# A change to a kernel

A Trainium2 kernel in raw Bass. Each change is traced through the code before it is run; then its result is given, and at the end why.

## The inputs

The reference program's inputs, by name, type and shape:

~~~text
L0_attn_x: float32 [32, 512, 256]
L0_attn_Wq: float32 [256, 256]
L0_attn_bq: float32 [256]
L0_attn_Wk: float32 [256, 256]
L0_attn_bk: float32 [256]
L0_attn_Wv: float32 [256, 256]
L0_attn_bv: float32 [256]
L0_attn_Wo: float32 [256, 256]
L0_attn_bo: float32 [256]
L0_ffn_ln_gamma: float32 [256]
L0_ffn_ln_beta: float32 [256]
L0_ffn_fc1_q: int32 [256, 1024]
L0_ffn_fc1_scales: float32 [2, 1024]
L0_ffn_fc1_bias: float32 [1024]
L0_ffn_fc2_q: int32 [1024, 256]
L0_ffn_fc2_scales: float32 [8, 256]
L0_ffn_fc2_bias: float32 [256]
~~~

## The kernel

This version passes the check below. Parts that the changes do not touch are left out, as marked.

~~~python
from contextlib import ExitStack
import concourse.bass as bass
from concourse import mybir
import numpy as np
F32 = mybir.dt.float32
F32R = mybir.dt.float32r
I32 = mybir.dt.int32
ALU = mybir.AluOpType
ACT = mybir.ActivationFunctionType
P = 128
EPS = 1e-5
class Event:
    def __init__(self, sem, per, step=1, early=0):
        self.sem, self.per, self.step, self.early = sem, per, step, early
    def done(self, instruction):
        return instruction.then_inc(self.sem, self.step)
    def value(self, batch, k):
        return (batch + self.early) * (self.per * self.step) + (k + 1) * self.step
class Waiter:
# ... lines 20 to 24 left out
    def need(self, event, shift=0, k=None):
        k = event.per - 1 if k is None else k
        if self.known.get((id(event), shift), -1) >= k:
            return
        self.known[(id(event), shift)] = k
        value = event.value(self.i + shift, k)
        if not isinstance(value, int) or value > 0:
            self.engine.wait_ge(event.sem, value)
def build(nc, x, wq_t, bq, wk_t, bk, wv_t, bv, wo_t, bo, gamma, beta, q1, sc1, b1, q2, sc2, b2, out):
    B, S, D = x.shape
    F = q1.shape[1]
    HEADS = 16
    HD = D // HEADS
    C = S // P
    T = D // P
    HT = HEADS // T
    FT = F // P
    HALF = P // 2
    U = C * T
    PAIRS = HT // 2
    ROWS = 6 * HD
    HV = HT // 2
    G1, G2 = sc1.shape[0], sc2.shape[0]
    SLOTS = 4
    WARM, WARM_BETWEEN = 22, 5
    assert D == 2 * P and S == 4 * P and HD == 16 and G1 == T and G2 == FT
    x_v = x.rearrange("b (c p) d -> b p c d", p=P)
    out_v = out.rearrange("b (c p) d -> b p c d", p=P)
    with ExitStack() as ctx:
        def sb(name, shape, dtype=F32):
            return ctx.enter_context(nc.sbuf_tensor(name, shape, dtype))
        def bank(name):
            return ctx.enter_context(nc.psum_tensor(name, [P, 512], F32))
        def sem(name):
            return ctx.enter_context(nc.semaphore(name))
        w_hi = {n: sb(f"w{n}_hi", [P, T, D], F32R) for n in "qkvo"}
        w_lo = {n: sb(f"w{n}_lo", [P, T, D], F32R) for n in "qkvo"}
        w1_q = sb("w1_q", [P, T, F], F32R)
        w2_hi, w2_lo = sb("w2_hi", [P, FT, D], F32R), sb("w2_lo", [P, FT, D], F32R)
# ... lines 64 to 70 stand in the diff
        bias_qk = sb("bias_qk", [P, 2, T])
        bias_qkm = sb("bias_qkm", [P, 2, T])
        bias_qk1 = sb("bias_qk1", [P, 2, T])
        scale_1 = sb("scale_1", [P, T, FT])
        bias_1 = sb("bias_1", [P, FT])
        beta_w1 = sb("beta_w1", [P, T, FT])
        bias_1in = sb("bias_1in", [P, FT])
        gamma_c, beta_c, bv_c = sb("gamma_c", [P, T]), sb("beta_c", [P, T]), sb("bv_c", [P, T])
        bias_o = sb("bias_o", [P, D])
        bias_2 = sb("bias_2", [P, D])
        x_in = sb("x_in", [P, C, D])
        xb = sb("xb", [P, C, D])
        x_hat = sb("x_hat", [P, C, D])
        xt_hi, xt_lo = sb("xt_hi", [P, T, S], F32R), sb("xt_lo", [P, T, S], F32R)
# ... lines 85 to 96 stand in the diff
        res = sb("res", [P, C, D])
        silu_f = sb("silu_f", [P, SLOTS, S])
        k_hi, k_lo = (silu_f[:, n * T:(n + 1) * T, :] for n in range(2))
        q_hi, q_lo = (tile_[:, :, :].rearrange("p h q -> p (h q)").rearrange("p (t s) -> p t s", t=T) for tile_ in probs)
        s_hi, s_lo = sb("s_hi", [P, FT, S], F32R), sb("s_lo", [P, FT, S], F32R)
        stats1, stats2 = sb("stats1", [P, C, 6]), sb("stats2", [P, C, 6])
        mv1, mv2 = sb("mv1", [P, C, 2]), sb("mv2", [P, C, 2])
        ve1, rstd1 = sb("ve1", [P, C]), sb("rstd1", [P, C])
        ln2_in, ln2_rstd = sb("ln2_in", [P, 2, C]), sb("ln2_rstd", [P, 2, C])
        res_mul, res_add, hn2_add = (sb(n, [P, C]) for n in ("res_mul", "res_add", "hn2_add"))
        stage_qkvo = {n: t for n, t in zip("qkvo", (phi_q, phi_k, k_tok[:, 0:T, :], k_tok[:, T:2 * T, :]))}
        def flat(ap):
            return ap.rearrange("p a n -> p (a n)")
        def by_group(ap):
            return ap.rearrange("p (g n) -> p g n", n=D)
# ... lines 112 to 116 left out
        num = [bank(f"num{t}") for t in range(T)]
# ... lines 118 to 125 left out
        BORROWED = {"v0": state_acc, "kt0": state_acc, "ht1": num[0], "f0a": num[0], "f0b": num[1], "wo1": num[0]}
# ... lines 127 to 132 left out
        def score_before(u, r):
            earlier = [s for s in STEPS[:STEPS.index((u, r))] if SCORES[s] == SCORES[u, r]]
            return earlier[-1] if earlier else None
        def qk_bank(is_q, m):
            return sc[is_q] if m else ring_bank("kq"[is_q] + "0")
        def by_head(ap):
            return flat(ap).rearrange("p (h q) -> p h q", h=HT)
        SCORE_TILES = (*(tile_[:, :, :] for tile_ in probs), by_head(phi_k[:, :, :]), by_head(clip[:, :, :]))
        SCORE_TILE = (0, 1, 0, 1, 0, 2, 1, 3)
        IN_PHI_K, IN_CLIP = (max(u for u in range(U) if SCORE_TILE[u] == n) for n in (2, 3))
        def masked_scores(u):
            return SCORE_TILES[SCORE_TILE[u]]
        def tile_before(u):
            earlier = [v for v in range(u) if SCORE_TILE[v] == SCORE_TILE[u]]
            return earlier[-1] if earlier else None
# ... lines 148 to 156 stand in the diff
            return ring_bank(f"z{n}") if A else sc[n]
        def ring_bank(use):
            return BORROWED[use] if use in BORROWED else ring[RING[use]]
        def ev(name, per, **more):
            return Event(sem(name), per, **more)
        load = ev("load", 1, step=16)
        ln1_st = ev("ln1_st", 1)
        ln1_mv = ev("ln1_mv", 1)
        ln1_ve = ev("ln1_ve", 1)
        ln1_r = ev("ln1_r", 1)
        xhat = ev("xhat", 1)
        e_xb = ev("e_xb", 1)
        xt_pe, xt_h, xt_l = ev("xt_pe", T), ev("xt_h", T), ev("xt_l", T)
        qk_pe, qk_exp, qk_clip, phi = ev("qk_pe", 2 * T), ev("qk_exp", 2 * T), ev("qk_clip", 2 * T), ev("phi", 2 * T)
        v_pe, v_sb = ev("v_pe", C // 2), ev("v_sb", C)
        kt_pe, kt_sb = ev("kt_pe", C // 2), ev("kt_sb", C // 2)
        kcum, qkcum = ev("kcum", T), ev("qkcum", T)
        e_kh, e_kl, e_qh, e_ql = ev("e_kh", T), ev("e_kl", T), ev("e_qh", T), ev("e_ql", T)
        k_out, q_out = ([ev(f"{n}_out{t}", 1, step=16 * 2) for t in range(T)] for n in "kq")
        k_in = [ev(f"k_in{t}", 1, step=16 * 3) for t in range(T)]
        q_in = [ev(f"q_in{t}", 1, step=16 * 6) for t in range(T)]
        sc_pe = ev("sc_pe", U)
        masked = [ev(f"masked{r}", U) for r in range(2)]
# ... lines 180 to 186 stand in the diff
        res_c, ln2_b = ev("res_c", 1), ev("ln2_b", 1)
        x_again = ev("x_again", 1, step=16)
        e_hn2 = ev("e_hn2", C)
        F_ = dict(early=1)
        res_m, e_res = ev("res_m", 1, **F_), ev("e_res", 1, **F_)
        ht_pe, ht_h, ht_l = ev("ht_pe", T, **F_), ev("ht_h", T, **F_), ev("ht_l", T, **F_)
        f_pe = ev("f_pe", T * FT, **F_)
        f_a, f_b = ev("f_a", FT, **F_), ev("f_b", FT, **F_)
        silu, sh, sl = ev("silu", FT, **F_), ev("sh", FT, **F_), ev("sl", FT, **F_)
# ... lines 196 to 201 stand in the diff
        p_split_a, p_split_v, p_v, p_pe = sem("p_split_a"), sem("p_split_v"), sem("p_v"), sem("p_pe")
        LAST_READ = {
            "ht0": (ht_l, 0), "v1": (v_sb, 3), "kt1": (kt_sb, 1), "rb0": (rb_sb, 0),
            "rb1": (rb_sb, 1), "z0": (e_out, 0), "z1": (e_out, 1), "wo0": (e_x1, 0),
            "xt0": (xt_l, 0), "xt1": (xt_l, 1), "k0": (phi, 0), "q0": (phi, 1),
        } | {f"f{j}{ab}": ((f_a, f_b)["ab".index(ab)], j) for j in range(FT) for ab in "ab"}
        def batch_shift(use):
            return -1 if use in FFN_USES else 1 if use in NEXT_USES else 0
        def free_bank(w, use, present):
            if use == "v0":
                w.need(masked[1], -1)
                return
            if use == "kt0":
                w.need(v_sb, 0, 1)
                return
# ... lines 217 to 250 left out
        def pe_projection(e, w, n, m, s, present):
# ... lines 252 to 255 left out
            cols = slice(m * P, (m + 1) * P)
# ... lines 257 to 259 left out
        def pe_tokens(e, w, n, lhs, use, present, event):
            free_bank(w, use, present)
            for h in range(2):
                toks = slice((2 * int(use[-1]) + h) * P, (2 * int(use[-1]) + h + 1) * P)
                last = pe_split3(e, ring_bank(use)[:, h * D:(h + 1) * D], [
                    ((lhs[0][:, t, toks], lhs[1][:, t, toks]), (w_hi[n][:, t, :], w_lo[n][:, t, :])) for t in range(T)])
            event.done(last)
        def pe_transposes(e, w, src, t, use, present, event, chunk_ready=None):
            free_bank(w, use, present)
            for c in range(C):
                if chunk_ready:
                    chunk_ready(c)
                last = e.transpose(ring_bank(use)[:, c * P:(c + 1) * P], src[:, c, t * P:(t + 1) * P], ident[:, :])
            event.done(last)
        def pe_iteration(e, i, A, Fn, N, N2, preparation=None, bias_products=None):
            w = Waiter(e, i)
            present = {u for u in USES if (Fn if u in FFN_USES else N if u in NEXT_USES else A)}
            def first_transposes():
                for n in range(WARM):
                    e.matmul(ring[2][:, 0:P], ident[:, :], ident[:, :], start=True, stop=True)
                for c in range(C):
# ... lines 281 to 284 left out
                    for t in range(T):
                        last = e.transpose(ring_bank(f"xt{t}")[:, c * P:(c + 1) * P], x_hat[:, c, t * P:(t + 1) * P], ident[:, :])
# ... lines 287 to 295 left out
            def fc1(j):
                if not Fn:
                    return
                cols = slice(j * P, (j + 1) * P)
                for t in range(T):
                    w.need(ht_l, -1, t)
                    if not A and j == 0:
                        w.need(attn, -1, 1)
                    elif A:
# ... lines 305 to 311 left out
                    bank_ = ffn_bank(j, t, A)
                    e.matmul(bank_[:, :], w1_q[:, t, cols], gt_hi[:, t, :], start=True, stop=False)
                    f_pe.done(e.matmul(bank_[:, :], w1_q[:, t, cols], gt_lo[:, t, :], start=False, stop=True))
            def fc2(c, shift=-1):
                if not Fn:
                    return
                n, h = divmod(c, 2)
# ... lines 319 to 323 left out
                toks = slice(c * P, (c + 1) * P)
                last = pe_split3(e, ring_bank(f"z{n}")[:, h * D:(h + 1) * D], [
# ... lines 326 to 328 left out
            def fc2_group(j):
# ... lines 330 to 333 left out
                def target(c):
                    return z_bank(c // 2, A)[:, c % 2 * D:(c % 2 + 1) * D]
                for c in range(C):
                    toks = slice(c * P, (c + 1) * P)
                    e.matmul(target(c), s_hi[:, j, toks], w2_hi[:, j, :], start=(j == 0 and c % 2 == 0), stop=False,
                             skip_group_check=True)
                    e.matmul(target(c), s_hi[:, j, toks], w2_lo[:, j, :], start=False, stop=False, skip_group_check=True)
                w.need(sl, -1, j)
                for c in range(C):
                    last = e.matmul(target(c), s_lo[:, j, c * P:(c + 1) * P], w2_hi[:, j, :], start=False,
                                    stop=(j == FT - 1), skip_group_check=True)
                    if j == FT - 1 and c % 2:
                        z_pe.done(last)
            def k_transposes(n):
                w.need(phi, 0, 2)
                free_bank(w, f"kt{n}", present)
                for h in range(2):
                    for t in range(T):
                        c = 2 * n + h
                        last = e.transpose(ring_bank(f"kt{n}")[:, (h * T + t) * P:(h * T + t + 1) * P],
                                           phi_k[:, t, c * P:(c + 1) * P], ident[:, :])
                kt_pe.done(last)
            def scores(u):
                t, c = divmod(u, C)
# ... lines 358 to 360 left out
                toks = slice(c * P, (c + 1) * P)
# ... lines 362 to 374 left out
            def from_state(u):
                t, c = divmod(u, C)
                if c:
                    w.need(snap, 0, t)
                    last = e.matmul(num[t][:, c * P:(c + 1) * P], state[:, t * (C - 1) + c - 1, :],
                                    phi_q[:, t, c * P:(c + 1) * P], start=False, stop=False, skip_group_check=True)
                    if c == C - 1:
                        num_pe.done(last)
            def update_states():
                w.need(kt_sb, 0, 1)
                w.need(v_sb, 0, C - 2)
                for t in range(T):
                    for c in range(C - 1):
                        later = C - 1 - c
                        for pair in range(HT // 2):
                            rows = slice(32 * pair, 32 * pair + 32)
                            last = e.matmul(
                                state_sums(t)[rows, 32 * c:32 * (C - 1)].rearrange("p (n a x) -> p n a x", n=later, a=2),
                                k_tok[:, c, t * P + 32 * pair:t * P + 32 * pair + 32],
                                v_pad[:, c, t * HT // 2 + pair, 0:4:3, :][:, None, :, :].to_broadcast([P, later, 2, HD]),
                                start=(c == 0), stop=True, skip_group_check=True)
                upd_pe.done(last)
            def values(u):
                t, c = divmod(u, C)
# ... lines 399 to 401 left out
                if c == 0 and Fn:
                    w.need(f_b, -1, 0)
                if u == C:
                    w.need(rden, 0)
                for odd in range(2):
                    for pair in range(HT // 2):
                        last = e.matmul(
                            num[t][32 * pair:32 * pair + 32, c * P:(c + 1) * P],
                            v_pad[:, c, t * HT // 2 + pair, 2 * odd:2 * odd + 2, :],
                            masked_scores(u)[:, 2 * pair + odd, :],
                            start=(c == 0 and odd == 0), stop=(odd == 1), skip_group_check=True)
                av_pe.done(last)
            def denominators():
                w.need(qkcum, 0)
                if Fn:
                    w.need(f_b, -1, 0)
                else:
                    w.need(attn, -1, 1)
# ... lines 420 to 440 stand in the diff
                    pe_projection(e, w, "k", m, 1, present)
                    pe_projection(e, w, "q", m, 1, present)
            def project_v(n):
                if A:
                    w.need(xt_l)
                    pe_tokens(e, w, "v", (xt_hi, xt_lo), f"v{n}", present, v_pe)
            def output_projection():
                w.need(at_l)
                for n in range(2):
                    pe_tokens(e, w, "o", (gt_hi, gt_lo), f"wo{n}", present, wo_pe)
            if not A and N:
                first_transposes()
                for n in range(WARM_BETWEEN):
                    e.matmul(num[1][:, 0:P], ident[:, :], ident[:, :], start=True, stop=True)
                preparation()
# ... lines 456 to 459 left out
            if not A:
# ... lines 461 to 467 left out
                    fc2_group(j)
                return
            project_v(0)
            if Fn:
                ffn_in()
            project_v(1)
            scores(0)
            k_transposes(0)
            k_transposes(1)
            fc1(0)
            fc1(1)
            scores(1)
            fc1(2)
            update_states()
            values(0)
# ... lines 483 to 489 stand in the diff
            from_state(1)
            fc1(4)
            scores(4)
            from_state(2)
            spread_reciprocals(0)
            values(3)
            fc1(5)
            from_state(3)
            scores(5)
            fc1(6)
            values(4)
            scores(6)
            spread_reciprocals(1)
            fc1(7)
            scores(7)
# ... lines 505 to 522 left out
        def mask_half(e, w, u, r):
# ... lines 524 to 532 left out
            masked[r].done(e.tensor_tensor(
                half_probs(u, r), score_bank(u, r)[:, :].rearrange("p (h q) -> p h q", h=HV),
                causal[:, None, :].to_broadcast([P, HV, P]), ALU.mult))
        def ve_norm_x(e, w, s):
# ... lines 537 to 546 left out
            ln1_ve.done(e.tensor_scalar(ve1[:, :], mv1[:, :, 1], EPS, None, ALU.add))
        def ve_x_hat(e, w, s, c):
            w.need(ln1_r, s)
            w.need(xt_pe, s - 1)
            last = e.tensor_scalar(x_hat[:, c, :], x_in[:, c, :], mv1[:, c, 0:1], rstd1[:, c:c + 1],
                                   ALU.subtract, ALU.mult)
# ... lines 553 to 556 left out
        def ve_lo(e, w, bank_, hi, lo, t, hi_event, shift, event):
            w.need(hi_event, shift, t)
            event.done(e.tensor_tensor(lo[:, t, :], bank_, hi[:, t, :].bitcast(F32), ALU.subtract))
        def ve_iteration(e, i, A, Fn, N, N2, preparation=(None, None, None)):
            w = Waiter(e, i)
            def features(n, s):
# ... lines 563 to 568 left out
                phi.done(e.scalar_tensor_tensor(
                    out=dst[:, m, :], in0=qk_bank(is_q, m)[:, :], scalar=bias_qk1[:, 1 - is_q, m:m + 1],
                    in1=clip[:, n % 2, :], op0=ALU.add, op1=ALU.max))
# ... lines 572 to 574 left out
            def cumulate(t, s):
                w.need(phi, s, 2 * t)
                w.need(at_h, s - 1, t)
                kcum.done(e.tensor_tensor_scan(qk[:, t, :], ones[:, 0:1].to_broadcast([P, S]), phi_k[:, t, :], 0.0,
                                               ALU.mult, ALU.add))
            def split_lo(t, s):
                w.need(e_qh, s, t)
                w.need(av_pe, s - 1)
                e_ql.done(e.tensor_tensor(q_lo[:, t, :].bitcast(F32R), phi_q[:, t, :], q_hi[:, t, :], ALU.subtract))
            def split_k_lo(t, s):
                w.need(e_kh, s, t)
                e_kl.done(e.tensor_tensor(k_lo[:, t, :].bitcast(F32R), phi_k[:, t, :], k_hi[:, t, :], ALU.subtract))
            def ffn_scaled(j):
# ... lines 588 to 592 left out
                f_a.done(e.tensor_scalar(silu_f[:, j % SLOTS, :], ffn_bank(j, 0, A)[:, :], scale_1[:, 0, j:j + 1],
                                         bias_1[:, j:j + 1], ALU.mult, ALU.add))
            def ffn_sum(j):
                if not Fn:
                    return
                if not A and 0 < j < FT - 1:
# ... lines 599 to 602 left out
                f_b.done(e.scalar_tensor_tensor(out=slot, in0=ffn_bank(j, 1, A)[:, :], scalar=scale_1[:, 1, j:j + 1],
                                                in1=slot, op0=ALU.mult, op1=ALU.add))
                if not A and j == 0:
                    ffn_scaled(1)
            def mask(u):
                if u == 0:
                    for t in range(T):
                        w.need(q_out[t], 0)
                for r in range(2):
                    mask_half(e, w, u, r)
            def snapshots(t):
                w.need(upd_pe, 0)
                ns = slice(t * (C - 1), (t + 1) * (C - 1))
                snap.done(e.tensor_tensor(
                    state[:, ns, :].rearrange("p n (g x) -> p n g x", x=32),
                    state_sums(t).rearrange("p (n x) -> p n x", x=32)[:, :, None, :].to_broadcast([P, C - 1, HT // 2, 32]),
# ... lines 619 to 628 stand in the diff
                attn.done(e.tensor_tensor(qk[:, t, :], num[t][:, :], qk[:, t, :], ALU.mult))
            def final(n, shift=-1, bank_=None):
                w.need(z_pe, shift, n)
                w.need(e_res, shift)
                w.need(store, shift - 1)
                if A and not N:
                    w.need(av_pe, 0, IN_CLIP)
                cs = slice(2 * n, 2 * n + 2)
                e_out.done(e.scalar_tensor_tensor(
                    out=clip[:, n, :], in0=(bank_ or z_bank(n, A))[:, :], scalar=0.5,
                    in1=res[:, cs, :].rearrange("p c d -> p (c d)"), op0=ALU.mult, op1=ALU.add))
            def residual():
                w.need(res_c, -1)
                w.need(e_out, -2)
                for c in range(C):
                    last = e.tensor_scalar(res[:, c, :], x1[:, c, :], res_mul[:, c:c + 1], res_add[:, c:c + 1],
                                           ALU.mult, ALU.add)
                res_m.done(last)
            def ffn_input_lo():
                for t in range(T):
                    w.need(ht_h, -1, t)
                    ht_l.done(e.scalar_tensor_tensor(
                        out=gt_lo[:, t, :], in0=ring_bank(f"ht{t}")[:, :], scalar=gamma_c[:, t:t + 1],
                        in1=gt_hi[:, t, :].bitcast(F32), op0=ALU.mult, op1=ALU.subtract))
            def input_norm():
                if Fn:
# ... lines 655 to 657 left out
            def input_lo():
                for t in range(T):
                    ve_lo(e, w, ring_bank(f"xt{t}")[:, :], xt_hi, xt_lo, t, xt_h, 1, xt_l)
            def attention_lo(t):
                ve_lo(e, w, qk[:, t, :], gt_hi, gt_lo, t, at_h, 0, at_l)
            def attention_sum():
                w.need(e_xb)
                w.need(res_m, -1)
                for n in range(2):
                    w.need(wo_pe, 0, n)
                    cs = slice(2 * n, 2 * n + 2)
                    e_x1.done(e.tensor_tensor(x1[:, cs, :], ring_bank(f"wo{n}")[:, :].rearrange("p (c d) -> p c d", c=2),
                                              xb[:, cs, :], ALU.add))
# ... lines 671 to 679 left out
                e.tensor_scalar(ln2_in[:, 0, :], mv2[:, :, 1], EPS, None, ALU.add)
                ln2_ve.done(e.tensor_scalar(ln2_in[:, 1, :], mv2[:, :, 1], 1.0 + EPS, EPS * EPS, ALU.mult, ALU.add))
            def norm_factors():
                w.need(ln2_r, 0)
                ln2_b.done(e.scalar_tensor_tensor(out=hn2_add[:, :], in0=mv2[:, :, 0], scalar=-1.0, in1=ln2_rstd[:, 1, :],
                                                  op0=ALU.mult, op1=ALU.mult))
                e.tensor_scalar(res_mul[:, :], ln2_rstd[:, 0, :], 1.0, None, ALU.add)
                res_c.done(e.scalar_tensor_tensor(out=res_add[:, :], in0=mv2[:, :, 0], scalar=-1.0, in1=ln2_rstd[:, 0, :],
                                                  op0=ALU.mult, op1=ALU.mult))
            if not A and N:
# ... lines 690 to 705 left out
            if not A:
# ... lines 707 to 717 left out
            if Fn:
# ... lines 719 to 758 left out
            if N and Fn:
                cumulate(1, 1)
            attention_sum()
            if N and not Fn:
# ... lines 763 to 767 left out
            if not Fn:
# ... lines 769 to 773 left out
            if Fn:
                norm_factors()
            if Fn:
# ... lines 777 to 779 left out
            if Fn and N:
                final(1)
        def ac_iteration(e, i, A, Fn, N, N2, preparation=None):
            w = Waiter(e, i)
            def transposed_hi(use, t, pe_event, hi, shift, event):
                w.need(pe_event, shift, t)
                event.done(e.activation(hi[:, t, :], ring_bank(use)[:, :], ACT.Copy))
            def ffn_scaled(j):
                if not (Fn and A):
# ... lines 789 to 794 left out
                f_a.done(e.activation(silu_f[:, j % SLOTS, :], ring_bank(f"f{j}a")[:, :], ACT.Identity,
                                      bias=bias_1[:, j:j + 1], scale=scale_1[:, 0, j:j + 1]))
            def ffn_silu(j):
                if not Fn:
# ... lines 799 to 804 left out
                sh.done(e.activation(s_hi[:, j, :], slot, ACT.Copy))
            def k_split_hi(t, s):
                w.need(sl, s - 2)
                w.need(phi, s, 2 * t)
                e_kh.done(e.activation(k_hi[:, t, :].bitcast(F32R), phi_k[:, t, :], ACT.Copy))
            def q_split_hi(t, s):
                w.need(phi, s, 2 * t + 1)
                w.need(av_pe, s - 1)
                e_qh.done(e.activation(q_hi[:, t, :].bitcast(F32R), phi_q[:, t, :], ACT.Copy))
            def exponentials(t, s):
                for n in (2 * t, 2 * t + 1):
# ... lines 816 to 824 left out
                    qk_clip.done(e.activation(part, qk_bank(is_q, m)[:, :], ACT.Relu,
                                              bias=bias_qkm[:, 1 - is_q, m:m + 1], scale=-1.0))
                    w.need(qk_clip, s, n)
                    qk_exp.done(e.activation(part, part, ACT.Exp, scale=-1.0))
            def values_out(n):
                for c in (2 * n, 2 * n + 1):
# ... lines 831 to 834 left out
                    v_sb.done(e.activation(
                        v_pad[:, c, :, 0:4:3, :],
                        ring_bank(f"v{n}")[:, h * D:(h + 1) * D].rearrange("p (r a x) -> p r a x", a=2, x=HD),
                        ACT.Copy))
            def ffn_norm():
                w.need(ln2_b, -1)
                for c in range(C):
                    e_hn2.done(e.activation(hn2[:, c, :], x1[:, c, :], ACT.Identity, bias=hn2_add[:, c:c + 1],
                                            scale=ln2_rstd[:, 1, c:c + 1]))
            def ffn_input_hi():
                for t in range(T):
                    w.need(wo_pe, -1)
                    w.need(ht_pe, -1, t)
                    ht_h.done(e.activation(gt_hi[:, t, :], ring_bank(f"ht{t}")[:, :], ACT.Copy,
                                           scale=gamma_c[:, t:t + 1]))
            def keys_out(n):
                w.need(kt_pe, 0, n)
# ... lines 852 to 865 stand in the diff
            def input_hi():
                for t in range(T):
                    w.need(v_pe, 0)
                    transposed_hi(f"xt{t}", t, xt_pe, xt_hi, 1, xt_h)
            def attention_hi(t):
                w.need(attn, 0, t)
                w.need(f_pe, -1)
                at_h.done(e.activation(gt_hi[:, t, :], qk[:, t, :], ACT.Copy))
            if Fn:
                e.activation(table_warm[:, 0:1], ones[:, 0:1], ACT.Silu)
                ffn_norm()
                ffn_input_hi()
            if A:
                values_out(0)
                values_out(1)
                keys_out(0)
                keys_out(1)
            ffn_scaled(0)
            ffn_scaled(1)
# ... lines 885 to 896 stand in the diff
                reciprocals_out(0)
            ffn_scaled(5)
            ffn_silu(4)
            ffn_scaled(6)
            ffn_silu(5)
            if A:
                reciprocals_out(1)
            ffn_scaled(7)
            if A:
                attention_hi(0)
            if N:
                input_hi()
            ffn_silu(6)
            ffn_silu(7)
            if N:
# ... lines 912 to 914 left out
            if A:
                attention_hi(1)
            if N:
                q_split_hi(0, 1)
                exponentials(1, 1)
                k_split_hi(1, 1)
                q_split_hi(1, 1)
            if preparation:
                preparation()
        def po_norm(e, w, s):
            w.need(ln1_ve, s)
            w.need(xhat, s - 1)
            ln1_r.done(e.tensor_tensor(rstd1[:, :], ve1[:, :], minus_half[:, 0, :], ALU.pow))
        def po_iteration(e, i, A, Fn, N, N2):
            w = Waiter(e, i)
            def ffn_lo(j):
                if not Fn:
                    return
# ... lines 933 to 941 stand in the diff
                ffn_lo(j)
                if Fn and not A and j in (4, 5):
                    w.need(res_m, -1)
                    for c in (2 * j - 8, 2 * j - 7):
                        last = e.tensor_tensor(res[:, c, :], res[:, c, :], bias_2[:, :], ALU.add)
                    if j == 5:
                        e_res.done(last)
            if Fn and A:
                w.need(res_m, -1)
                e_res.done(e.tensor_tensor(res[:, :, :], res[:, :, :], bias_2[:, None, :].to_broadcast([P, C, D]), ALU.add))
            if N:
                for t in range(T):
                    w.need(kcum, 1, t)
                    w.need(phi, 1, 2 * t + 1)
                    qkcum.done(e.tensor_tensor(qk[:, t, :], qk[:, t, :], phi_q[:, t, :], ALU.mult))
            if A:
# ... lines 958 to 969 left out
        def sp_stack(e, w, t, s):
            w.need(e_kl, s, t)
            for n, part in enumerate((k_hi, k_lo)):
                e.dma_start(k_rows[t, n], part[:, t, :]).then_inc(k_out[t].sem, 16)
            w.need(e_ql, s, t)
            for n, part in enumerate((q_hi, q_lo)):
                e.dma_start(q_rows[t, n], part[:, t, :]).then_inc(q_out[t].sem, 16)
            w.need(k_out[t], s)
            for n, part in enumerate((0, 1, 0)):
                e.dma_start(k_stack[2 * HD * n:2 * HD * (n + 1), t, :, :].bitcast(F32),
                            k_rows[t, part].rearrange("(g r) n -> r g n", g=PAIRS)).then_inc(k_in[t].sem, 16)
            w.need(q_out[t], s)
            for n, part in enumerate((0, 0, 1)):
                for odd in range(2):
                    first = HD * (2 * n + odd)
                    e.dma_start(q_stack[first:first + HD, t, :, odd, :].bitcast(F32),
                                q_rows[t, part].rearrange("(g a r) n -> a r g n", g=PAIRS, a=2)[odd])\
                        .then_inc(q_in[t].sem, 16)
        def sp_iteration(e, i, A, Fn, N, N2, preparation=None):
            w = Waiter(e, i)
            def sp_store(n):
                w.need(e_out, -1, n)
                cs = slice(2 * n, 2 * n + 2)
# ... lines 993 to 998 left out
            if Fn:
# ... lines 1000 to 1004 left out
            if Fn:
                sp_store(1)
        def run(e, iteration, ffn_preparation=None, **first):
            iteration(e, 0, True, False, True, True, **first)
            if ffn_preparation:
                ffn_preparation()
            with e.Fori(1, B - 2) as i:
                iteration(e, i, True, True, True, True)
            iteration(e, B - 2, True, True, True, False)
            iteration(e, B - 1, True, True, False, False)
            iteration(e, B, False, True, False, False)
        def early(e, *events):
            for v in events:
                e.sem_inc(v.sem, v.per * v.step)
# ... lines 1019 to 1025 stand in the diff
            return ap.rearrange("(t p) -> p t", p=P)
        def on_all(ap):
            return ap.rearrange("(a d) -> a d", a=1).to_broadcast([P, D])
        @block.sync
        def _(e):
            e.dma_start(x_in[:, :, :], x_v[0]).then_inc(load.sem, 16)
            src = {"q": wq_t, "k": wk_t, "v": wv_t, "o": wo_t}
            for n in WORDER:
                e.dma_start(stage_of(n), src[n].rearrange("(t p) n -> p t n", p=P)).then_inc(p_wdma[n], 16)
            e.dma_start(bias_o[:, :], on_all(bo)).then_inc(p_dma, 16)
            for t in range(T):
                e.dma_start(w1_i[t], q1[t * P:(t + 1) * P, :]).then_inc(p_wdma["1"], 16)
            early(e, store)
            e.wait_ge(p_const, CONSTS - 1)
            e.wait_ge(p_zero, 1)
            sp_iteration(e, -1, False, False, True, True, lambda: e.wait_ge(p_v, V_W1))
            for n in range(2):
                e.dma_start(w2_i[n], q2[n * F // 2:(n + 1) * F // 2, :].rearrange("(g p) n -> p g n", p=P))\
                    .then_inc(p_wdma["2"], 16)
                e.dma_start(sc2_b[n][:, :, :],
                            sc2[n * FT // 2:(n + 1) * FT // 2, :].rearrange("(a g) n -> a g n", a=1)
                            .to_broadcast([P, FT // 2, D])).then_inc(p_wdma["2"], 16)
# ... lines 1048 to 1057 left out
            e.wait_ge(store.sem, store.value(B - 1, 1))
        @block.scalar
        def _(e):
# ... lines 1061 to 1067 left out
            for n in WORDER:
                e.wait_ge(p_wdma[n], 16)
                e.activation(w_hi[n][:, :, :], stage_of(n), ACT.Copy).then_inc(p_split_a, 1)
# ... lines 1071 to 1073 left out
            e.wait_ge(p_const, CONSTS)
            def weights_2_hi():
                e.wait_ge(p_v, V_W2)
                for n in range(2):
                    e.activation(w2_hi[:, n * FT // 2:(n + 1) * FT // 2, :], w2_f[n][:, :, :], ACT.Copy)\
                        .then_inc(p_split_a, 1)
            run(e, ac_iteration, preparation=weights_2_hi)
        @block.gpsimd
        def _(e):
            for tile_, value in ((ident, 0.0), (head_ones, 1.0), (causal, 1.0), (head_one, 1.0)):
                e.memset(tile_[:], value).then_inc(p_const, 1)
            e.memset(ones[:, :], 1.0).then_inc(p_const, 1)
            e.memset(minus_half[:, :, :], -0.5).then_inc(p_const, 1)
            e.wait_ge(p_const, 6)
            n = 6
            def select(ap, compare, base, pattern, mult, fill):
                nonlocal n
                e.affine_select(out=ap, in_=ap, compare_op=compare, fill=fill, base=base, pattern=pattern,
                                channel_multiplier=mult).then_inc(p_const, 1)
                n += 1
                e.wait_ge(p_const, n)
            select(ident[:, :], ALU.not_equal, 0, [[-1, P]], 1, 1.0)
# ... lines 1096 to 1110 stand in the diff
        def _(e):
            def weights_lo(names):
                for n in names:
                    e.wait_ge(p_split_a, WORDER.index(n) + 1)
                    e.tensor_tensor(w_lo[n][:, :, :], stage_of(n), w_hi[n][:, :, :].bitcast(F32), ALU.subtract)\
                        .then_inc(p_split_v, 1)
            def projections():
                weights_lo("kq")
                e.wait_ge(p_bias, 16 * 2)
                e.tensor_scalar(bias_qk1[:, :, :], bias_qk[:, :, :], 1.0, None, ALU.add).then_inc(p_v, 1)
                e.tensor_scalar(bias_qkm[:, :, :], bias_qk[:, :, :], -1.0, None, ALU.mult).then_inc(p_v, 1)
            e.memset(q_stack[:, 1, :, :, :].bitcast(F32), 0.0).then_inc(p_zero, 1)
            early(e, ht_l, f_b, e_out, res_m)
            ve_norm_x(e, Waiter(e, -1), 1)
            def weights_1():
                weights_lo("vo")
                e.wait_ge(p_wdma["1"], 16 * T)
                for t in range(T):
                    last = e.tensor_scalar(w1_q[:, t, :], w1_i[t], -128.0, None, ALU.add)
                last.then_inc(p_v, 1)
            def weights_2():
                e.wait_ge(xt_pe.sem, xt_pe.value(1, T - 1))
                e.wait_ge(p_wdma["2"], 16 * 4)
                for n in range(2):
                    last = e.scalar_tensor_tensor(out=w2_f[n][:, :, :], in0=w2_i[n], scalar=-128.0,
                                                  in1=sc2_b[n][:, :, :], op0=ALU.add, op1=ALU.mult)
# ... lines 1137 to 1139 left out
            e.tensor_tensor(bias_o[:, :], num[0][:, 0:D], bias_o[:, :], ALU.add).then_inc(p_v, 1)
            e.tensor_scalar(beta_w1[:, :, :], num[0][:, D:D + T * FT].rearrange("p (t j) -> p t j", t=T), 1.0, None,
                            ALU.mult).then_inc(p_v, 1)
            def ffn_preparation():
                e.wait_ge(p_late, 16 * 4)
                e.tensor_scalar(bias_2[:, :], bias_2[:, :], 0.5, None, ALU.mult).then_inc(p_v, 1)
                e.wait_ge(p_v, V_BETA)
                e.tensor_tensor(beta_w1[:, :, :], beta_w1[:, :, :], scale_1[:, :, :], ALU.mult).then_inc(p_v, 1)
                e.wait_ge(p_v, V_BIAS_2 + 1)
                e.tensor_tensor(beta_w1[:, 0, :], beta_w1[:, 0, :], beta_w1[:, 1, :], ALU.add).then_inc(p_v, 1)
                e.wait_ge(p_v, V_BIAS_2 + 2)
                e.tensor_tensor(bias_1[:, :], beta_w1[:, 0, :], bias_1in[:, :], ALU.add).then_inc(p_v, 1)
            def weights_2_lo(n):
                e.wait_ge(p_split_a, len(WORDER) + 1 + n)
                rows = slice(n * FT // 2, (n + 1) * FT // 2)
                e.tensor_tensor(w2_lo[:, rows, :], w2_f[n][:, :, :], w2_hi[:, rows, :].bitcast(F32), ALU.subtract)                    .then_inc(p_split_v, 1)
# ... lines 1156 to 1158 left out
        def _(e):
            e.wait_ge(p_const, 7)
            early(e, ht_pe, f_pe, z_pe)
            def bias_products():
                e.wait_ge(p_dma, 16 * 4)
                for t in range(T):
                    e.matmul(num[0][:, 0:D], bv_c[:, t:t + 1].to_broadcast([P, P]), stage_of("o")[:, t, :],
                                    start=(t == 0), stop=(t == T - 1))
                e.wait_ge(p_v, V_W1)
                for t in range(T):
                    for j in range(FT):
                        n = D + t * FT + j
                        last = e.matmul(num[0][:, n:n + 1], w1_q[:, t, j * P:(j + 1) * P].bitcast(F32),
# ... lines 1172 to 1197 left out
~~~

## The check

Each version is built for the chip and then run in the instruction-level simulator with its race detector on. The run must end, and the outputs must be finite and agree with the reference within bounds. A version can fail by a data race, a semaphore race, a deadlock, NaN or inf, wrong values, a read of memory that it has not written, or a refusal by the build. The simulator fills memory that was never written with NaN and refuses most reads of bytes that still belong to an earlier tile.

## Change 1, to the kernel above

~~~diff
--- before.py
+++ after.py
@@ -64,7 +64,7 @@
         ident = sb("ident", [P, P])
         head_ones = sb("head_ones", [P, P])
         causal = sb("causal", [P, P])
-        head_one = sb("head_one", [P, 32])
+        head_one = sb("head_one", [P, 2, 32])
         ones = sb("ones", [P, 1])
         table_warm = sb("table_warm", [P, 1])
         minus_half = sb("minus_half", [P, 2, C])
@@ -85,12 +85,14 @@
         clip = sb("clip", [P, 2, S])
         phi_q, phi_k = sb("phi_q", [P, T, S]), sb("phi_k", [P, T, S])
         qk = sb("qk", [P, T, S])
-        rden_tok = sb("rden_tok", [P, T, C, HT])
         k_stack, q_stack = sb("k_stack", [ROWS, T, PAIRS, S], F32R), sb("q_stack", [ROWS, T, PAIRS, 2, S], F32R)
         k_tok = sb("k_tok", [P, C, D])
         v_pad = sb("v_pad", [P, C, HT * T // 2, 4, HD])
         probs = [sb(f"probs{n}", [P, HT, P]) for n in range(2)]
-        den_rows = sb("den_rows", [P, 2 * P])
+        rden_full = sb("rden_full", [P, 2, P])
+        rden_parts = sb("rden_parts", [P, 2, P], F32R)
+        spread = sb("spread", [P, 2, P], F32R)
+        row_kind = sb("row_kind", [P, 4, 4])
         gt_hi, gt_lo = sb("gt_hi", [P, T, S], F32R), sb("gt_lo", [P, T, S], F32R)
         x1 = sb("x1", [P, C, D])
         hn2 = x_hat
@@ -148,9 +150,8 @@
         state = k_tok[:, :, :].rearrange("p c (a x) -> p (c a) x", a=2)
         def state_sums(t):
             return state_acc[:, t * (C - 1) * 32:(t + 1) * (C - 1) * 32]
-        def den_tok(t):
-            return num[1][:, 2 * P:4 * P].rearrange("p (x g h) -> p g x h", x=2, h=32)[:, 2 * t:2 * t + 2, :, 0:HT]
         TAIL = ((num[1], num[0]), (state_acc, ring[0]), (ring[1], ring[2]))
+        P_KIND, P_SPREAD = 6, 6 + T * 32 // HT + 1
         def ffn_bank(j, t, A):
             return ring_bank(f"f{j}{'ab'[t]}") if A else TAIL[j % 3][t]
         def z_bank(n, A):
@@ -180,7 +181,8 @@
         upd_pe, snap = ev("upd_pe", 1), ev("snap", T)
         num_pe = ev("num_pe", T)
         av_pe = ev("av_pe", U)
-        den_pe, den_sb, den_tr, rden, rspread, rb_pe, rb_sb = ev("den_pe", 1), ev("den_sb", 1), ev("den_tr", 1), ev("rden", 1), ev("rspread", 1), ev("rb_pe", T), ev("rb_sb", T)
+        den_pe, rden, rden_low, rden_made = ev("den_pe", 1), ev("rden", 1), ev("rden_low", 1), ev("rden_made", 1)
+        rb_pe, rb_sb = ev("rb_pe", T), ev("rb_sb", T)
         attn, at_h, at_l = ev("attn", T), ev("at_h", T), ev("at_l", T)
         wo_pe, e_x1 = ev("wo_pe", C // 2), ev("e_x1", C // 2)
         ln2_st, ln2_mv, ln2_ve, ln2_r = ev("ln2_st", 1), ev("ln2_mv", 1), ev("ln2_ve", 1), ev("ln2_r", 1)
@@ -196,6 +198,7 @@
         z_pe, e_out = ev("z_pe", C // 2, **F_), ev("e_out", C // 2, **F_)
         store = ev("store", 2, step=16, **F_)
         Waiter.idle = sem("idle")
+        p_spread = sem("p_spread")
         p_const, p_bias, p_dma = sem("p_const"), sem("p_bias"), sem("p_dma")
         p_zero, p_late, p_xhat = sem("p_zero"), sem("p_late"), sem("p_xhat")
         p_wdma = {n: sem(f"p_wdma_{n}") for n in ("k", "q", "v", "o", "1", "2")}
@@ -420,21 +423,21 @@
                 for t in range(T):
                     for half in range(2):
                         g = 2 * t + half
-                        last = e.matmul(num[1][32 * g:32 * g + 32, 0:2 * P], head_one[:, :],
-                                        qk[:, t, 2 * P * half:2 * P * (half + 1)], start=True, stop=True,
-                                        skip_group_check=True)
+                        for q in range(2):
+                            c = 2 * half + q
+                            last = e.matmul(num[1][32 * g:32 * g + 32, 0:P], head_one[:, q, :],
+                                            qk[:, t, c * P:(c + 1) * P], start=(q == 0), stop=(q == 1),
+                                            skip_group_check=True)
                 den_pe.done(last)
-            def denominators_back():
-                w.need(den_sb, 0)
-                for x in range(2):
-                    last = e.transpose(num[1][:, (2 + x) * P:(3 + x) * P], den_rows[:, x * P:(x + 1) * P], ident[:, :])
-                den_tr.done(last)
             def spread_reciprocals(t):
-                w.need(rspread, 0)
+                w.need(rden_made, 0)
+                if not Fn:
+                    e.wait_ge(p_spread, P_SPREAD)
                 free_bank(w, f"rb{t}", present)
-                for c in range(C):
-                    last = e.transpose(ring_bank(f"rb{t}")[:, c * P:(c + 1) * P],
-                                       qk[:, t, c * P:(c + 1) * P], ident[:, :])
+                rows = slice(t * 2 * 32, (t + 1) * 2 * 32)
+                for half in range(2):
+                    last = e.matmul(ring_bank(f"rb{t}")[:, half * 2 * P:(half + 1) * 2 * P],
+                                    spread[rows, half, :], rden_parts[rows, :, :].rearrange("p q n -> p (q n)"), start=True, stop=True)
                 rb_pe.done(last)
             def project_kq(m):
                 if N:
@@ -483,7 +486,6 @@
             denominators()
             scores(2)
             fc1(3)
-            denominators_back()
             scores(3)
             values(1)
             values(2)
@@ -619,10 +621,10 @@
                     head_ones[:, :].rearrange("p (g x) -> p g x", x=32)[:, None, :, :].to_broadcast([P, C - 1, HT // 2, 32]),
                     ALU.mult))
             def reciprocals():
-                w.need(den_tr, 0)
-                for t in range(T):
-                    last = e.reciprocal(rden_tok[:, t, :, :].rearrange("p (a x) h -> p a x h", a=2), den_tok(t))
-                rden.done(last)
+                w.need(den_pe, 0)
+                if not Fn:
+                    e.wait_ge(p_spread, P_SPREAD)
+                rden.done(e.reciprocal(rden_full[:, 0, :], num[1][:, 0:P]))
             def attention(t):
                 w.need(rb_sb, 0, t)
                 w.need(num_pe, 0, t)
@@ -852,14 +854,15 @@
                 w.need(num_pe, -1)
                 kt_sb.done(e.activation(k_tok[:, 2 * n:2 * n + 2, :],
                                         ring_bank(f"kt{n}")[:, :].rearrange("p (c d) -> p c d", c=2), ACT.Copy))
-            def denominators_out():
-                w.need(den_pe, 0)
-                den_sb.done(e.activation(den_rows[:, :], num[1][:, 0:2 * P], ACT.Copy))
-            def reciprocals_spread():
+            def reciprocals_low():
                 w.need(rden, 0)
-                rspread.done(e.activation(qk[:, :, :].rearrange("p t (c h x) -> p (t c h) x", c=C, x=HD),
-                                          rden_tok[:, :, :, :].rearrange("p t c h -> p (t c h)")[:, :, None]
-                                          .to_broadcast([P, U * HT, HD]), ACT.Copy))
+                if not Fn:
+                    e.wait_ge(p_spread, P_SPREAD)
+                for q in range(2):
+                    e.activation(rden_parts[:, q, :], rden_full[:, 0, :], ACT.Copy, scale=row_kind[:, 2 + q, 0:1])
+                for q in (1, 0):
+                    last = e.activation(rden_full[:, q, :], rden_full[:, 0, :], ACT.Copy, scale=row_kind[:, q, 0:1])
+                rden_low.done(last)
             def reciprocals_out(t):
                 w.need(rb_pe, 0, t)
                 rb_sb.done(e.activation(qk[:, t, :], ring_bank(f"rb{t}")[:, :], ACT.Copy))
@@ -885,12 +888,10 @@
             ffn_silu(0)
             ffn_scaled(2)
             ffn_silu(1)
-            if A:
-                denominators_out()
             ffn_scaled(3)
             ffn_silu(2)
             if A:
-                reciprocals_spread()
+                reciprocals_low()
             ffn_scaled(4)
             ffn_silu(3)
             if A:
@@ -933,9 +934,14 @@
                 w.need(sh, -1, j)
                 w.need(z_pe, -2)
                 sl.done(e.tensor_tensor(s_lo[:, j, :], silu_f[:, j % SLOTS, :], s_hi[:, j, :].bitcast(F32), ALU.subtract))
+            def reciprocal_parts():
+                w.need(rden_low, 0)
+                rden_made.done(e.tensor_tensor(rden_parts[:, :, :], rden_full[:, :, :], rden_parts[:, :, :].bitcast(F32), ALU.subtract))
             ffn_lo(0)
             ffn_lo(1)
             for j in range(2, FT):
+                if A and j == 3:
+                    reciprocal_parts()
                 if A and j == FT - 2:
                     w.need(x_again, 0)
                     e_xb.done(e.tensor_tensor(xb[:, :, :], xb[:, :, :], bias_o[:, None, :].to_broadcast([P, C, D]), ALU.add))
@@ -1019,7 +1025,7 @@
         block = ctx.enter_context(nc.Block())
         WORDER = "kqvo"
         V_W1, V_BIAS_O, V_BETA, V_W2, V_BIAS_2 = 3, 4, 5, 6, 7
-        CONSTS = 6 + 6 + 1 + 1
+        CONSTS = 6 + 8 + 1 + 1
         def stage_of(n):
             return stage_qkvo[n][:, 0:T, 0:D]
         def per_feature(ap):
@@ -1096,15 +1102,41 @@
             blocks = head_ones[:, :].rearrange("p (h x) -> p h x", x=HD)
             select(blocks, ALU.is_ge, 0, [[-HD, HT], [0, HD]], 1, 0.0)
             select(blocks, ALU.is_ge, HD - 1, [[HD, HT], [0, HD]], -1, 0.0)
-            select(head_one[:, :], ALU.is_ge, 0, [[-HD, 32]], 1, 0.0)
-            select(head_one[:, :], ALU.is_ge, HD - 1, [[HD, 32]], -1, 0.0)
+            heads = head_one[:, :, :].rearrange("p q (d h) -> p (q d) h", h=HT)
+            select(heads, ALU.is_ge, 0, [[0, 64 // HT], [-HD, HT]], 1, 0.0)
+            select(heads, ALU.is_ge, HD - 1, [[0, 64 // HT], [HD, HT]], -1, 0.0)
+            select(head_one[:, 0, :], ALU.is_ge, 2 * HT - 1, [[-1, 32]], 0, 0.0)
+            select(head_one[:, 1, :], ALU.is_ge, -2 * HT, [[1, 32]], 0, 0.0)
             select(causal[:, :], ALU.is_ge, 0, [[1, P]], -1, 0.0)
             e.memset(q_stack[:, 0, :, :, :].bitcast(F32), 0.0).then_inc(p_const, 1)
             early(e, e_res, sl)
             po_norm(e, Waiter(e, -1), 1)
+            def reciprocal_rows(e):
+                kinds = row_kind[:, :, :].rearrange("p (k q) g -> p k q g", k=2)
+                ones_at = rden_full[:, :, :].rearrange("p a (h x) -> p a h x", x=HD)
+                e.memset(row_kind[:, :, :], 1.0).then_inc(p_spread, 1)
+                e.memset(rden_full[:, :, :], 0.0).then_inc(p_spread, 1)
+                e.wait_ge(p_spread, 2)
+                e.affine_select(out=kinds, in_=kinds, compare_op=ALU.is_ge, fill=0.0, base=0,
+                                pattern=[[-HT, 2], [-2 * HT, 2], [-32, 4]], channel_multiplier=1).then_inc(p_spread, 1)
+                e.wait_ge(p_spread, 3)
+                e.affine_select(out=kinds, in_=kinds, compare_op=ALU.is_ge, fill=0.0, base=2 * HT - 1,
+                                pattern=[[0, 2], [2 * HT, 2], [32, 4]], channel_multiplier=-1).then_inc(p_spread, 1)
+                e.wait_ge(p_spread, 4)
+                e.tensor_tensor(row_kind[:, :, 0:2], row_kind[:, :, 0:2], row_kind[:, :, 2:4], ALU.add).then_inc(p_spread, 1)
+                e.wait_ge(p_spread, 5)
+                e.tensor_tensor(row_kind[:, :, 0:1], row_kind[:, :, 0:1], row_kind[:, :, 1:2], ALU.add).then_inc(p_spread, 1)
+                for n in range(T * 32 // HT):
+                    t, d = divmod(n, 32 // HT)
+                    e.wait_ge(p_spread, P_KIND + n)
+                    e.affine_select(out=ones_at, in_=ones_at, compare_op=ALU.not_equal, fill=1.0, base=-(64 * t + HT * d),
+                                    pattern=[[-32, 2], [-1, HT], [0, HD]], channel_multiplier=1).then_inc(p_spread, 1)
+                e.wait_ge(p_spread, P_SPREAD - 1)
+                e.tensor_tensor(spread[:, :, :], rden_full[:, :, :], rden_full[:, :, :], ALU.mult).then_inc(p_spread, 1)
             e.wait_ge(xhat.sem, xhat.value(0, 0))
             e.memset(v_pad[:, :, :, :, :], 0.0).then_inc(p_const, 1)
             po_iteration(e, -1, False, False, True, True)
+            reciprocal_rows(e)
             e.wait_ge(p_v, V_BIAS_O)
             run(e, po_iteration, lambda: e.wait_ge(p_v, V_BIAS_2))
         @block.vector
~~~

### Trace

1. The diff, hunk by hunk.
 - `head_one` grows to [P,2,32].
 - `rden_tok` and `den_rows` go; `rden_full`, `rden_parts` and `spread` (the last two F32R) and `row_kind` arrive.
 - `den_tok` goes; `P_KIND, P_SPREAD` arrive.
 - Events `den_sb`, `den_tr`, `rspread` go; `rden_low`, `rden_made` and semaphore `p_spread` arrive.
 - Denominators accumulate in `num[1][32g:32g+32, 0:P]`; the transposes back are gone.
 - `spread_reciprocals` becomes matmuls into `rb{t}`.
 - DVE takes the reciprocal straight from PSUM.
 - ACT gets `reciprocals_low`, Pool gets `reciprocal_parts`.
 - `CONSTS` gains 2; Pool gets two more selects and `reciprocal_rows`.

2. Space. P=128, T=2, C=4, S=512, D=256, HT=8, PAIRS=4, FT=8 (the last call is `ffn_silu(7)`).
 - Weights: 16384+8192+16384 = 40960.
 - Constants up to `minus_half`: 1536+256+8+32, giving 42792. Small biases: 264, giving 43056. `bias_o`, `bias_2`: 45104.
 - `x_in`, `xb`, `x_hat`: 57392. `xt`: 65584. `clip`, `phi`, `qk`: 81968. Stacks 16384+32768: 131120. `k_tok`, `v_pad`, `probs`: 151600.
 - New tiles 3*1024+64: 154736. `gt`: 162928. `x1`, `res`: 171120. `silu_f`: 179312. `s_hi`, `s_lo`: 212080. Statistics: 400, giving 212480.
 - The Trainium skill's SBUF page gives about 208 KiB usable, 212992 bytes, so 512 remain. Rounding each small tile to 32 bytes adds about 256, which still fits. It is tight, and the exact rounding in this builder is not shown.

3. `head_one`. `heads` has dims (q d)=8 and h=8. The two selects keep 16h <= p <= 16h+15. Next, `2 * HT - 1` with step -1 keeps columns j <= 15 in q=0, and `-2 * HT` with step 1 keeps j >= 16 in q=1. Selects number 1+2+2+2+1 = 8, so `CONSTS` = 6+8+1+1 = 16. SP's `CONSTS - 1` = 15 covers the q_stack memset. Each select waits for itself, so the series is ordered, and Pool's later `qkcum` orders PE's read.

4. Denominators. For t=0, half=0 (g=0): q=0 starts and writes all 32 rows, with rows 16–31 zero; q=1, not started, adds chunk 1 into rows 16–31. For g=3, chunks 2 and 3 of t=1 land in rows 96–127. Is a partial sum lost to another `start`? Groups sit in different quadrants, and the Trainium skill's PSUM page says `first_mm` clears only the quadrants written. So row 32g+16q+8k+h holds head h, chunk 2*half+q, in two copies k. All 128 rows are nonzero, so the reciprocal has no zero row.

5. PSUM conflict on `num[1]`. DVE reads columns 0:P after `w.need(den_pe, 0)`. PE's next use of `num[1]` in the printed sequence is `values(4)`, where `if u == C: w.need(rden, 0)` stands. `from_state(1..3)` are t=0 and use `num[0]`. That read is fenced.

6. `row_kind`. The view is (k q) g. The first select needs p >= 8k+16q+32g, the second p <= 15+16q+32g. Adding over g ([0:2]+[2:4], then 0+1) leaves in `row_kind[:, q, 0]` both copies of chunk q, and in `row_kind[:, 2+q, 0]` only the second copy. Every step waits for the previous count: 2, 3, 4, 5, 6.

7. `p_spread` counts. Two memsets, two selects, two adds: 6 = `P_KIND`. Eight selects wait 6..13 and end at 14; `P_SPREAD - 1` = 14 with P_SPREAD = 6+8+1 = 15; the final multiply makes 15. Only Pool increments it, so no other increment can meet a wait.

8. `spread`. A one is put where p = 64t+8d+32a+h, with n giving t=n//4, d=n%4. n=0: p=h+32a. n=5: p=64+8+32a+h. n=7: p=64+24+32a+h. So in `spread[64t:64t+64, half]` the quadrant of that half feeds output partitions 16h..16h+15 from all four rows 8d+h, and the other quadrant is zero.

9. Values. ACT writes `rden_parts[:, q]` = rounded reciprocal in the second copy of chunk q, zero elsewhere. `rden_full[:, q]` then becomes the reciprocal on both copies of chunk q. Does q=0 destroy the source before q=1 uses it? The order is `for q in (1, 0)`, so index 1 is made first and index 0 is scaled in place last. Pool subtracts: first copy r-0, rounded to F32R; second copy r-hi. The matmul sums hi+lo for that q only; columns half*256+q*128+n match chunk 2*half+q. This equals the old broadcast, provided Pool and ACT round alike; a difference would only be of the order of the rounding.

10. Operands. K=64 at partition 0 or 64, M=128, N=256: legal start and one bank. Both halves of one t use the same row tile and one bank, disjoint columns, with no accumulation between them, so two `start=True` do no harm. Both F32R operands are written as F32R by ACT and Pool. Pool touches SBUF only. ACT's [P,1] scale on Copy is the form `gamma_c` also takes.

11. First trip and reuse. `rden_full` is scratch for `reciprocal_rows`; iteration 0 has Fn False, so DVE, ACT and PE each wait for 15 before using it, `row_kind` or `spread`. In trip i, could DVE overwrite `rden_full` while Pool of i-1 reads it? DVE's `attention` of i-1 waited `rb_sb`, which followed `rb_pe`, which followed `rden_made`. ACT's writes to `rden_parts` follow its own `reciprocals_out` waits on `rb_pe` of i-1. Both reuses are ordered.

12. `qk`. It is no longer overwritten early; `reciprocals_out` writes it after `rb_pe`, which lies behind `den_pe` through `rden`, `rden_low`, `rden_made`. The scores' reads are elsewhere.

13. Deadlock. Pool: lo(0), lo(1), lo(2), parts, lo(3). lo(2) needs `silu(2)`, which ACT issues before `reciprocals_low`. Low needs `rden`, which now needs only `den_pe`, less than before. PE reaches `spread_reciprocals(0)` after fc1(4) and scores(4); parts depends on nothing PE issues later, since fc1(3) precedes. DVE's exact place for `reciprocals` is left out, but its wait became weaker. Iteration 0 Pool: `reciprocal_rows` waits only on itself, before `run`. No cycle appears.

14. Removed waits. `den_sb`, `den_tr`, `rspread` have no remaining printed user. ACT's three unsignalled activations precede the signalled one on an engine whose queue is strict FIFO, so `rden_low` covers them.

15. Weighing. The layout, counts and fences agree. The riskiest new access is DVE's direct reciprocal from `num[1]`, closed by `if u == C: w.need(rden, 0)`; the remaining doubts are the 512 spare bytes of SBUF and the left-out lines. The forecast is a pass.

Verdict before the run: it passes the check (chance of passing: 84 in 100).

### Result

The version passed the check.

## Why change 1 passed

A near version was refused by the build:

~~~text
AssertionError: ran out of SBUF while allocating tensor stats1 (dt.float32[128, 4, 6]); need 96B, have 64B (base=229280, top=229344)
  line 1225, in kernel: build(nc, *args, out)
  line 105, in build: stats1, stats2 = sb("stats1", [P, C, 6]), sb("stats2", [P, C, 6])
  line 55, in sb: return ctx.enter_context(nc.sbuf_tensor(name, shape, dtype))
~~~

From that version to this one:

~~~diff
--- before.py
+++ after.py
@@ -90,5 +90,4 @@
         v_pad = sb("v_pad", [P, C, HT * T // 2, 4, HD])
         probs = [sb(f"probs{n}", [P, HT, P]) for n in range(2)]
-        rden_rows = sb("rden_rows", [P, P])
         rden_full = sb("rden_full", [P, 2, P])
         rden_parts = sb("rden_parts", [P, 2, P], F32R)
@@ -624,5 +623,7 @@
             def reciprocals():
                 w.need(den_pe, 0)
-                rden.done(e.reciprocal(rden_rows[:, :], num[1][:, 0:P]))
+                if not Fn:
+                    e.wait_ge(p_spread, P_SPREAD)
+                rden.done(e.reciprocal(rden_full[:, 0, :], num[1][:, 0:P]))
             def attention(t):
                 w.need(rb_sb, 0, t)
@@ -859,6 +860,7 @@
                     e.wait_ge(p_spread, P_SPREAD)
                 for q in range(2):
-                    e.activation(rden_full[:, q, :], rden_rows[:, :], ACT.Copy, scale=row_kind[:, q, 0:1])
-                    last = e.activation(rden_parts[:, q, :], rden_rows[:, :], ACT.Copy, scale=row_kind[:, 2 + q, 0:1])
+                    e.activation(rden_parts[:, q, :], rden_full[:, 0, :], ACT.Copy, scale=row_kind[:, 2 + q, 0:1])
+                for q in (1, 0):
+                    last = e.activation(rden_full[:, q, :], rden_full[:, 0, :], ACT.Copy, scale=row_kind[:, q, 0:1])
                 rden_low.done(last)
             def reciprocals_out(t):
~~~

The version holds most narrowly on SBUF space and on the reuse that buys it. The near version kept `rden_rows`, [P, P] of fp32, 512 bytes per partition. Its message stops at `stats1`: 96 bytes needed, 64 left (`base=229280, top=229344`). Dropping the tile moves that base to 228768 and leaves 576. The tiles from `stats1` through `hn2_add` take 400 bytes, or 480 if each is rounded to 32, so 96 to 176 remain. The deciding rule, that all tiles must end by `top`, comes from the message.

The reciprocal now lands in `rden_full[:, 0, :]`, which is also one of the products and the scratch of `reciprocal_rows`. Three places keep that sound in the code. ACT makes both `rden_parts` halves first. `for q in (1, 0)` then scales index 0 last, after index 1 has read it. `e.wait_ge(p_spread, P_SPREAD)` in `reciprocals` holds DVE until Pool has finished with the scratch in the first iteration. Later reuse is ordered through `rden_made`, `rb_pe` and `rb_sb`. The hazards of other orders are not run.

On a chip. No chip run of this version is shown, and a pass in the simulator leaves that open.

The trace in hindsight. The forecast was right. Steps 2, 9 and 11 decided it: the space sum, the order `(1, 0)`, and the waits on 15. Step 2 is false in "so 512 remain", repeated in step 15 as "the 512 spare bytes". The message gives 576 bytes free at `stats1` once `rden_rows` is gone; less the 400 bytes that follow, at most 176 remain, and 96 if the small tiles are rounded to 32. Its conclusion that the version fits stands. The result settles the doubts about space and, within the check's bounds, the rounding of ACT and Pool in step 9. Step 13 rested partly on the left-out place of `reciprocals`. Its "needs only `den_pe`" and "its wait became weaker" do not hold in the first iteration, where `reciprocals` also waits for `P_SPREAD`; step 11 has that wait, and it closes no cycle because `reciprocal_rows` waits only on its own counts and what Pool waits for from DVE ahead of it DVE issues before `run`.

To carry over. When a tile is removed to fit SBUF and its value is folded into a tile that is both source and result, add up the remaining bytes against the allocator's top, then check that the in-place write comes last, as ACT's write of `rden_full[:, 0, :]` does here over exactly the view that its earlier activations read, and that the first write waits for the earlier scratch use.
